# A change to a kernel

A Trainium2 kernel in Tile for eight cores. Each change is traced through the code before it is run; then its result is given, and at the end why.

## The inputs

From the reference program:

~~~python
kernel_name = 'mk_adj_preln_d2_adj_r2_659172'
_drawn_inputs = setup_float32
def setup_float32(seed: int=0):
    np.random.seed(seed)
    _w = jnp.asarray
    def _rec_inputs():
        import jax
        import jax.numpy as jnp
        _gk = jax.random.key(0)
        x = -0.0005207 + 1.001 * jax.random.normal(jax.random.fold_in(_gk, 1), (8192, 128), jnp.float32)
        _a = jax.random.bernoulli(jax.random.fold_in(_gk, 2), 0.00195312, (8192, 8192))
        _a = jnp.logical_or(_a, jnp.swapaxes(_a, -1, -2))
        _a = jnp.logical_or(_a, jnp.eye(8192, dtype=bool))
        _af = _a.astype(jnp.float32)
        adj = _af
        return (x, adj)
    x, adj = _rec_inputs()
    def _L0_gnn_setup():
        import jax, jax.numpy as jnp
        import numpy as np
        N = 4096
        D = 128
        ALPHA = 0.2
        NEG_INF = -9000000000000000.0
        key = jax.random.key(0)
        k1, k2, k3, k4, k5, k6 = jax.random.split(key, 6)
        inputs = jax.random.normal(k1, (N, D), dtype=jnp.float32)
        adj = (jax.random.uniform(k2, (N, N)) < 32.0 / N).astype(jnp.float32)
        adj = jnp.maximum(adj, jnp.eye(N, dtype=jnp.float32))
        cmt_weight = jax.random.uniform(k3, (N, 1), dtype=jnp.float32)
        W = jax.random.normal(k4, (D, D), dtype=jnp.float32) * (1.0 / np.sqrt(D))
        a1 = jax.random.normal(k5, (D, 1), dtype=jnp.float32) * 0.1
        a2 = jax.random.normal(k6, (D, 1), dtype=jnp.float32) * 0.1
        return {'inputs': inputs, 'adj': adj, 'cmt_weight': cmt_weight, 'W': W, 'a1': a1, 'a2': a2}
    _L0_gnn_all = _L0_gnn_setup()
    _L0_gnn_in = {k: v for k, v in _L0_gnn_all.items() if k in ('cmt_weight', 'W', 'a1', 'a2')}
    del _L0_gnn_all
    def _L1_gnn_setup():
        import jax, jax.numpy as jnp
        import numpy as np
        N = 10000
        D = 128
        F = 128
        K = F // 8
        key = jax.random.key(0)
        k1, k2, k3, k4, k5 = jax.random.split(key, 5)
        h = jax.random.normal(k1, (N, D), dtype=jnp.float32)
        adj = jax.random.uniform(k2, (N, N), dtype=jnp.float32)
        W1 = jax.random.normal(k3, (D, K), dtype=jnp.float32) * 0.05
        W2 = jax.random.normal(k4, (K, D, F), dtype=jnp.float32) * 0.05
        b = jax.random.normal(k5, (K, F), dtype=jnp.float32) * 0.05
        return {'h': h, 'adj': adj, 'W1': W1, 'W2': W2, 'b': b}
    _L1_gnn_all = _L1_gnn_setup()
    _L1_gnn_in = {k: v for k, v in _L1_gnn_all.items() if k in ('W1', 'W2', 'b')}
    del _L1_gnn_all
    return {'x': x, 'adj': adj, 'L0_gnn_cmt_weight': _L0_gnn_in['cmt_weight'], 'L0_gnn_W': _L0_gnn_in['W'], 'L0_gnn_a1': _L0_gnn_in['a1'], 'L0_gnn_a2': _L0_gnn_in['a2'], 'L1_gnn_W1': _L1_gnn_in['W1'], 'L1_gnn_W2': _L1_gnn_in['W2'], 'L1_gnn_b': _L1_gnn_in['b']}
def setup_float32(seed=0):
    import zlib
    import numpy as np
    out = dict(_drawn_inputs(seed))
    spreads = {}
    factors = {'L0_gnn_a1': 6.427, 'L1_gnn_b': 6.357}
    for name, (base, spread) in spreads.items():
        noise = np.random.default_rng([zlib.crc32(name.encode()), seed]).standard_normal(out[name].shape)
        drawn = base * np.exp(spread * noise) if base else spread * noise
        out[name] = jnp.asarray(drawn.astype(out[name].dtype))
    for name, factor in factors.items():
        out[name] = (out[name] * factor).astype(out[name].dtype)
    return out
def setup_inputs():
    return {k: jnp.asarray(v).astype(jnp.bfloat16) for k, v in setup_float32(0).items()}
~~~

## The kernel

This version passes the check below.

~~~python
from contextlib import ExitStack
from concourse import mybir
from concourse.masks import make_identity
BF = mybir.dt.bfloat16
F32 = mybir.dt.float32
A = mybir.AluOpType
AF = mybir.ActivationFunctionType
GROUPS = [list(range(8))]
R = 1024
D = 128
K = 16
EPS = 1e-5
TINY = 1e-32
SHIFT = 24.0
BIG = 2.0 ** 126
def input_shard_spec():
    rows = ("core_a", "core_b", "hbm")
    return {"x": (rows, None), "adj": (rows, None)}
def kernel(tc, ins, outs):
    nc = tc.nc
    x, adj, out = ins["x"], ins["adj"], outs[0]
    W, a1, a2 = ins["L0_gnn_W"], ins["L0_gnn_a1"], ins["L0_gnn_a2"]
    W1, W2, b = ins["L1_gnn_W1"], ins["L1_gnn_W2"], ins["L1_gnn_b"]
    units = [(r, th * 4 + j) for th in range(2) for r in range(8) for j in range(4)]
    NU = len(units)
    with ExitStack() as st:
        st.enter_context(tc.manual_schedule())
        cp = st.enter_context(tc.sbuf_pool(name="const", bufs=1))
        wp = st.enter_context(tc.sbuf_pool(name="work", bufs=2))
        sc = st.enter_context(tc.sbuf_pool(name="scratch", bufs=1))
        adjp = st.enter_context(tc.sbuf_pool(name="adjt", bufs=1))
        tp_ = st.enter_context(tc.psum_pool(name="tps", bufs=4))
        accp = st.enter_context(tc.psum_pool(name="accps", bufs=1))
        NNAT, NP, NM = 5, 5, 4
        POFF, MOFF = NNAT * 2048, (NNAT + NP) * 2048
        NQ = 64
        nat = {}
        def load(q):
            th, r, Tq = q // 32, (q // 4) % 8, q % 4
            t = sc.tile([128, 2, 512], BF, name=f"nat{q}", offset=(q % NNAT) * 2048)
            j0 = r * R + th * 512
            nc.sync.dma_start(out=t[:], in_=adj[Tq * 256:(Tq + 1) * 256, j0:j0 + 512].rearrange("(p s) j -> p s j", s=2))
            nat[q] = t
        xs = cp.tile([128, 8, D], BF, name="xs", tag="xs")
        xr = x[:, :].rearrange("(T p s) d -> p T s d", p=128, s=2)
        for g in range(2):
            nc.sync.dma_start(out=xs[:, 4 * g:4 * g + 4, :].rearrange("p (T s) d -> p T s d", s=2), in_=xr[:, 2 * g:2 * g + 2])
        Wext = cp.tile([128, 128], BF, name="Wext")
        nc.scalar.dma_start(out=Wext[:], in_=W[:, :])
        a12 = cp.tile([128, 2], BF, name="a12")
        nc.scalar.dma_start(out=a12[:, 1:2], in_=a2[:, :])
        nc.scalar.dma_start(out=a12[:, 0:1], in_=a1[:, :])
        nc.scalar.preload_act_table_set("natural_log_exp_and_others")
        for q in range(NNAT):
            load(q)
        ident = cp.tile([128, 128], BF, name="ident")
        make_identity(nc, ident[:])
        W1s = cp.tile([128, K], BF, name="W1s")
        nc.gpsimd.dma_start(out=W1s[:], in_=W1[:, :])
        W2s = cp.tile([128, K, 128], BF, name="W2s")
        nc.gpsimd.dma_start(out=W2s[:], in_=W2[:, :, :].rearrange("k c f -> c k f"))
        bs = cp.tile([K, 128], BF, name="bs")
        nc.gpsimd.dma_start(out=bs[:], in_=b[:, :])
        eps_t = cp.tile([128, 1], F32, name="eps_t")
        nc.vector.memset(eps_t[:], EPS)
        sh_t = cp.tile([128, 1], F32, name="sh_t")
        nc.vector.memset(sh_t[:], -SHIFT)
        tiny = cp.tile([128, 128], BF, name="tiny")
        nc.vector.memset(tiny[:], TINY)
        mine = cp.tile([128, 9, 130], BF, name="mine", tag="m1")
        nc.vector.memset(mine[:, 8, 128:130], 8.0)
        Wp = cp.tile([128, 8, 9, 130], BF, name="Wp", tag="gather")
        c1 = tc.collective(replica_groups=GROUPS, shared_outs=[Wp[:]], sems=2)
        cc1 = c1.__enter__()
        adjT = {}
        msk = {}
        Pt = {}
        def T(q):
            th, r, Tq = q // 32, (q // 4) % 8, q % 4
            if Tq == 0:
                adjT[r, th] = adjp.tile([128, 4, R], BF, name=f"aT{q}")
            ps = tp_.tile([128, 4, 256], BF, name="pT", tag="t")
            for j in range(4):
                for i in range(2):
                    c = (j // 2) * 256 + j % 2
                    nc.tensor.transpose(ps[:, j, i * 128:(i + 1) * 128], nat[q][:, i, c:c + 255:2], ident[:])
            nc.scalar.copy(adjT[r, th][:, :, Tq * 256:(Tq + 1) * 256], ps[:])
            if q + NNAT < NQ:
                load(q + NNAT)
        def aT(r, jt, lo, hi):
            return adjT[r, jt // 4][:, jt % 4, lo:hi]
        def mask_src(u):
            r, jt = units[u]
            return adjT[r, jt // 4][:, jt % 4, :]
        def mask_buf(u):
            msk[u] = sc.tile([128, R], BF, name=f"msk{u}", offset=MOFF + (u % NM) * 2048)
            return msk[u]
        def M_act(u):
            nc.scalar.activation(mask_buf(u)[:], mask_src(u), AF.Relu, scale=BIG)
        def XMP(u, act_m, pool_p):
            r, jt = units[u]
            P = sc.tile([128, R], BF, name=f"P{u}", offset=POFF + (u % NP) * 2048)
            nc.vector.tensor_scalar(P[:], Rb[:], Wp[:, r, jt, 129:130], None, op0=A.max)
            if not act_m:
                nc.vector.tensor_scalar(mask_buf(u)[:], mask_src(u), 0.0, None, op0=A.is_gt)
            eng = nc.gpsimd if pool_p else nc.vector
            eng.tensor_tensor(P[:], P[:], msk[u][:], op=A.min if act_m else A.mult)
            Pt[u] = P
        accs = [accp.tile([128, 3 if g < 2 else 2, 129], F32, name=f"acc0_{g}", tag=f"a{g}") for g in range(3)]
        def acc0(ib):
            return accs[ib // 3][:, ib % 3, :]
        def MM(u):
            r, jt = units[u]
            for ib in range(8):
                nc.tensor.matmul(acc0(ib), Pt[u][:, ib * 128:(ib + 1) * 128], Wp[:, r, jt, 0:129],
                                 start=(u == 0 and ib % 3 == 0), stop=False, skip_group_check=True)
        def ln_stats(src, nt):
            stats = wp.tile([128, nt, 6], F32, name="stats", tag="st")
            mv = wp.tile([128, nt, 2], F32, name="mv", tag="mv")
            rstd = wp.tile([128, nt], F32, name="rstd", tag="rs")
            for t in range(nt):
                nc.vector.bn_stats(stats[:, t, :], src(t))
            for t in range(nt):
                nc.vector.bn_aggr(mv[:, t, :], stats[:, t, :])
            nc.scalar.activation(rstd[:], mv[:, :, 1], AF.Ln, bias=eps_t[:, 0:1])
            nc.scalar.activation(rstd[:], rstd[:], AF.Exp, scale=-0.5)
            return mv, rstd
        def ln_norm(src, nt, mv, rstd):
            hn = wp.tile([128, nt, D], BF, name="hn", tag="hn")
            for t in range(nt):
                nc.vector.tensor_scalar(hn[:, t, :], src(t), mv[:, t, 0:1], rstd[:, t:t + 1], op0=A.subtract, op1=A.mult)
            return hn
        def ln_T(hn, nt, dst):
            ps = tp_.tile([128, nt * 128], BF, name="ph", tag="t")
            for t in range(nt):
                nc.tensor.transpose(ps[:, t * 128:(t + 1) * 128], hn[:, t, :], ident[:])
            nc.scalar.activation(dst, ps[:], AF.Relu)
        hT = wp.tile([128, R], BF, name="hT", tag="hT", bufs=1)
        vq = cp.tile([128, 8], F32, name="vq")
        def proj(g):
            ps = tp_.tile([128, 4, 128], F32, name="pwh", tag="t")
            pf = tp_.tile([128, 4], F32, name="pf", tag="t")
            for t in range(4):
                nc.tensor.matmul(pf[:, t:t + 1], hT[:, (4 * g + t) * 128:(4 * g + t + 1) * 128], w2c[:], start=(t == 0), stop=(t == 3), skip_group_check=True)
            for t in range(4):
                nc.tensor.matmul(ps[:, t, :], hT[:, (4 * g + t) * 128:(4 * g + t + 1) * 128], Wext[:], start=(t == 0), stop=(t == 3), skip_group_check=True)
            nc.scalar.activation(vq[:, 4 * g:4 * g + 4], pf[:], AF.Exp, scale=0.2)
            nc.scalar.activation(mine[:, 4 * g:4 * g + 4, 129:130].rearrange("p a b -> p (a b)"), pf[:], AF.Exp, scale=0.8, bias=sh_t[:, 0:1])
            nc.vector.tensor_tensor(mine[:, 4 * g:4 * g + 4, 0:128], ps[:], vq[:, 4 * g:4 * g + 4].unsqueeze(2).to_broadcast([128, 4, 128]), op=A.mult)
            nc.vector.tensor_copy(mine[:, 4 * g:4 * g + 4, 128:129].rearrange("p a b -> p (a b)"), vq[:, 4 * g:4 * g + 4])
        def bcast(cc, sem, dst, src):
            return cc.remote_dma_broadcast_einops(dst, src, remote_sem=sem, repeat="R p t f -> S p R t f")
        s0 = lambda t: xs[:, t, :]
        s1 = lambda t: xs[:, 4 + t, :]
        mv0, rs0 = ln_stats(s0, 4)
        psw = tp_.tile([128, 128], BF, name="psw", tag="t")
        nc.tensor.transpose(psw[:], Wext[:], ident[:])
        WT = cp.tile([128, 128], BF, name="WT")
        nc.vector.tensor_copy(WT[:], psw[:])
        T(0)
        hn0 = ln_norm(s0, 4, mv0, rs0)
        mv1, rs1 = ln_stats(s1, 4)
        psa = tp_.tile([128, 2], F32, name="psa", tag="t")
        nc.tensor.matmul(psa[:], WT[:], a12[:], start=True, stop=True)
        ln_T(hn0, 4, hT[:, 0:512])
        w2c = cp.tile([128, 1], BF, name="w2c")
        nc.vector.tensor_copy(w2c[:], psa[:, 1:2])
        w1bc = cp.tile([128, 128], BF, name="w1bc")
        nc.vector.tensor_copy(w1bc[:], psa[:, 0:1].to_broadcast([128, 128]))
        hn1 = ln_norm(s1, 4, mv1, rs1)
        proj(0)
        inc0 = bcast(cc1, cc1.sems[0], Wp[:, :, 0:4, :], mine[:, 0:4, :])
        T(1)
        ln_T(hn1, 4, hT[:, 512:1024])
        proj(1)
        pse = tp_.tile([128, 128], F32, name="pse", tag="t")
        for t in range(8):
            nc.tensor.matmul(pse[:], hT[:, t * 128:(t + 1) * 128], Wext[:], start=(t == 0), stop=(t == 7))
        nc.vector.tensor_copy(mine[:, 8, 0:128], pse[:])
        inc1 = bcast(cc1, cc1.sems[1], Wp[:, :, 4:9, :], mine[:, 4:9, :])
        Rb = cp.tile([128, R], BF, name="Rb")
        for g in range(2):
            ps = tp_.tile([128, 512], F32, name="pr", tag="t")
            nc.tensor.matmul(ps[:], w1bc[:], hT[:, g * 512:(g + 1) * 512], start=True, stop=True)
            nc.scalar.activation(Rb[:, g * 512:(g + 1) * 512], ps[:], AF.Exp, scale=-0.8, bias=sh_t[:, 0:1])
            nc.vector.tensor_scalar(Rb[:, g * 512:(g + 1) * 512], Rb[:, g * 512:(g + 1) * 512], 1.0, None, op0=A.min)
        cc1.wait_inc(cc1.sems[0], inc0, acquire=[Wp[:, :, 0:4, :]])
        cc1.wait_inc(cc1.sems[1], inc1, acquire=[Wp[:, :, 4:9, :]])
        esum = cp.tile([128, 129], BF, name="esum")
        x1 = cp.tile([128, 8, D], F32, name="x1", tag="m1")
        kinds, mm_at = {}, {}
        for u in range(NU):
            pool_p = u % 2 == 1 and u < NU - 2
            act_m = not pool_p and u >= NU - 12
            kinds[u] = (act_m, pool_p)
            mm_at.setdefault(u + (3 if pool_p else 1), []).append(u)
        nT = 2
        AHEAD = 8
        while nT < AHEAD:
            T(nT)
            nT += 1
        for s in range(NU + 2):
            while nT < min(NQ, s + AHEAD + 1):
                T(nT)
                nT += 1
            if s + 1 < NU and kinds[s + 1][0]:
                M_act(s + 1)
            if s < NU:
                XMP(s, *kinds[s])
            if s == 2:
                with nc.allow_low_precision(reason="uniform weights of rows with no neighbour"):
                    nc.vector.tensor_reduce(esum[:], Wp[:, :, 8, 0:129].rearrange("p r f -> p f r"), axis=mybir.AxisListType.X, op=A.add)
            for m in mm_at.get(s, []):
                MM(m)
        for ib in range(8):
            nc.tensor.matmul(acc0(ib), tiny[:], esum[:], start=False, stop=True, skip_group_check=True)
        c1.__exit__(None, None, None)
        Xp = cp.tile([128, 4, 8, 2, 128], BF, name="Xp", tag="gather")
        og = sc.tile([128, 8, 8, D], BF, name="og", offset=0)
        c2 = tc.collective(replica_groups=GROUPS, shared_outs=[Xp[:], og[:]], sems=8)
        cc2 = c2.__enter__()
        nodeT, h2T, px, Gs, sends = {}, {}, {}, {}, {}
        def front(g):
            ts = (2 * g, 2 * g + 1)
            rec = wp.tile([128, 2], F32, name="rec", tag="rec")
            for n, ib in enumerate(ts):
                nc.vector.reciprocal(rec[:, n:n + 1], acc0(ib)[:, 128:129])
            for n, ib in enumerate(ts):
                nc.scalar.activation(x1[:, ib, :], acc0(ib)[:, 0:128], AF.Relu, scale=rec[:, n:n + 1])
            v = x1[:, 2 * g:2 * g + 2, :]
            nc.vector.tensor_tensor(v, v, xs[:, 2 * g:2 * g + 2, :], op=A.add)
            xv = lambda t: x1[:, 2 * g + t, :]
            mv, rstd = ln_stats(xv, 2)
            hn = ln_norm(xv, 2, mv, rstd)
            h2T[g] = wp.tile([128, 256], BF, name="h2T", tag="h2T", bufs=4)
            ln_T(hn, 2, h2T[g][:])
        def node(g):
            ps = tp_.tile([K, 256], F32, name="pn", tag="t")
            nc.tensor.matmul(ps[:], W1s[:], h2T[g][:], start=True, stop=True)
            nodeT[g] = cp.tile([K, 256], BF, name=f"nodeT{g}")
            nc.scalar.copy(nodeT[g][:], ps[:])
            px[g] = accp.tile([128, 2, 128], F32, name=f"px{g}", tag=("d", "a2")[g % 2])
        def bc(g, k):
            pb = tp_.tile([128, 256], F32, name="pb", tag="t")
            nc.tensor.matmul(pb[:], W1s[:, k:k + 1].to_broadcast([128, 128]), h2T[g][:], start=True, stop=True)
            G = wp.tile([128, 256], BF, name="G", tag="G", bufs=4)
            nc.scalar.copy(G[:], pb[:])
            nc.vector.tensor_tensor(G[:], G[:], h2T[g][:], op=A.mult)
            Gs[g, k] = G
        def gm(g, k):
            for i in range(2):
                nc.tensor.matmul(px[g][:, i, :], Gs[g, k][:, i * 128:(i + 1) * 128], W2s[:, k, :],
                                 start=(k == 0 and i == 0), stop=(k == K - 1), skip_group_check=True)
        def send(g):
            mx = wp.tile([128, 2, 128], BF, name="mx", tag="mx")
            nc.scalar.copy(mx[:], px[g][:])
            sends[g] = bcast(cc2, cc2.sems[g], Xp[:, g], mx[:])
        acc1 = []
        def l1(g, ib, r):
            if not acc1:
                acc1.extend(accp.tile([128, 4, 128], F32, name=f"acc1_{i}", tag=f"a{i}") for i in range(2))
            for i in range(2):
                nc.tensor.matmul(acc1[ib // 4][:, ib % 4, :], aT(r, 2 * g + i, ib * 128, (ib + 1) * 128), Xp[:, g, r, i, :],
                                 start=(g == 0 and r == 0 and i == 0 and ib % 4 == 0), stop=False, skip_group_check=True)
        LAG = 2
        seq = [(g, k) for g in range(4) for k in range(K)]
        front(0)
        front(1)
        for n in range(len(seq) + LAG):
            if n < len(seq):
                g, k = seq[n]
                if k == 0:
                    node(g)
                if g == 0 and k in (4, 10):
                    front(2 + k // 8)
                bc(g, k)
            if n >= LAG:
                g, k = seq[n - LAG]
                gm(g, k)
                if k == K - 1:
                    send(g)
        for g in range(3):
            cc2.wait_inc(cc2.sems[g], sends[g], acquire=[Xp[:, g]])
            for ib in range(8):
                for r in range(8):
                    l1(g, ib, r)
        cc2.wait_inc(cc2.sems[3], sends[3], acquire=[Xp[:, 3]])
        mo = cp.tile([128, 8, D], BF, name="mo", tag="xs")
        for pc in range(4):
            for ib in (2 * pc, 2 * pc + 1):
                nc.tensor.matmul(acc1[ib // 4][:, ib % 4, :], nodeT[pc][:, (ib % 2) * 128:(ib % 2 + 1) * 128], bs[:], start=False, stop=False, skip_group_check=True)
                for r in range(8):
                    l1(3, ib, r)
            lo = (2 * pc) % 4
            nc.vector.scalar_tensor_tensor(mo[:, 2 * pc:2 * pc + 2, :], acc1[pc // 2][:, lo:lo + 2, :], 0.0, x1[:, 2 * pc:2 * pc + 2, :], op0=A.max, op1=A.add)
            inc = bcast(cc2, cc2.sems[4 + pc], og[:, :, 2 * pc:2 * pc + 2, :], mo[:, 2 * pc:2 * pc + 2, :])
            cc2.wait_inc(cc2.sems[4 + pc], inc, acquire=[og[:, :, 2 * pc:2 * pc + 2, :]])
        c2.__exit__(None, None, None)
        for pc in range(4):
            o = out[:, :].rearrange("(r T p s) d -> T p r (s d)", r=8, p=128, s=2)[pc]
            for g, eng in enumerate((nc.sync, nc.scalar)):
                eng.dma_start(out=o[:, 4 * g:4 * g + 4, :], in_=og[:, 4 * g:4 * g + 4, 2 * pc:2 * pc + 2, :].rearrange("p r s d -> p r (s d)"))
~~~

## The check

Each version is built for the chip and then run in the instruction-level simulator with its race detector on. The run must end, and the outputs must be finite and agree with the reference within bounds. A version can fail by a data race, a semaphore race, a deadlock, NaN or inf, wrong values, a read of memory that it has not written, or a refusal by the build. The simulator fills memory that was never written with NaN and refuses most reads of bytes that still belong to an earlier tile. Tile gives a tile its slot at its first write; tiles of one tag take their slots in the order in which the code first writes them, while other ready work may be reordered; a deadlock over slots is found when the kernel is built.

## Change 1, to the kernel above

~~~diff
--- before.py
+++ after.py
@@ -9,6 +9,10 @@
 R = 1024
 D = 128
 K = 16
+NA = 6
+NB = 2
+WA = NA * 128
+WB = NB * 128
 EPS = 1e-5
 TINY = 1e-32
 SHIFT = 24.0
@@ -21,32 +25,35 @@
     x, adj, out = ins["x"], ins["adj"], outs[0]
     W, a1, a2 = ins["L0_gnn_W"], ins["L0_gnn_a1"], ins["L0_gnn_a2"]
     W1, W2, b = ins["L1_gnn_W1"], ins["L1_gnn_W2"], ins["L1_gnn_b"]
-    units = [(r, th * 4 + j) for th in range(2) for r in range(8) for j in range(4)]
-    NU = len(units)
+    unitsA = [(r, (th * 4 + j, th * 4 + j + 1), 0, WA) for th in range(2) for r in range(8) for j in (0, 2)]
+    unitsB = [(r, tuple(range(4 * th, 4 * th + 4)), WA, WB) for th in range(2) for r in range(8)]
+    units = unitsA + unitsB
+    NUA, NU = len(unitsA), len(units)
     with ExitStack() as st:
         st.enter_context(tc.manual_schedule())
         cp = st.enter_context(tc.sbuf_pool(name="const", bufs=1))
         wp = st.enter_context(tc.sbuf_pool(name="work", bufs=2))
-        sc = st.enter_context(tc.sbuf_pool(name="scratch", bufs=1))
+        natp = st.enter_context(tc.sbuf_pool(name="nat", bufs=1))
         adjp = st.enter_context(tc.sbuf_pool(name="adjt", bufs=1))
-        tp_ = st.enter_context(tc.psum_pool(name="tps", bufs=4))
+        ep = st.enter_context(tc.sbuf_pool(name="ew", bufs=1))
+        tp_ = st.enter_context(tc.psum_pool(name="tps", bufs=1))
         accp = st.enter_context(tc.psum_pool(name="accps", bufs=1))
-        NNAT, NP, NM = 5, 5, 4
-        POFF, MOFF = NNAT * 2048, (NNAT + NP) * 2048
+        NNAT = 9
         NQ = 64
         nat = {}
         def load(q):
             th, r, Tq = q // 32, (q // 4) % 8, q % 4
-            t = sc.tile([128, 2, 512], BF, name=f"nat{q}", offset=(q % NNAT) * 2048)
+            t = natp.tile([128, 2, 512], BF, name=f"nat{q}", offset=(q % NNAT) * 2048)
             j0 = r * R + th * 512
             nc.sync.dma_start(out=t[:], in_=adj[Tq * 256:(Tq + 1) * 256, j0:j0 + 512].rearrange("(p s) j -> p s j", s=2))
             nat[q] = t
         xs = cp.tile([128, 8, D], BF, name="xs", tag="xs")
         xr = x[:, :].rearrange("(T p s) d -> p T s d", p=128, s=2)
+        Wext = cp.tile([128, 128], BF, name="Wext")
         for g in range(2):
+            if g == 1:
+                nc.sync.dma_start(out=Wext[:], in_=W[:, :])
             nc.sync.dma_start(out=xs[:, 4 * g:4 * g + 4, :].rearrange("p (T s) d -> p T s d", s=2), in_=xr[:, 2 * g:2 * g + 2])
-        Wext = cp.tile([128, 128], BF, name="Wext")
-        nc.scalar.dma_start(out=Wext[:], in_=W[:, :])
         a12 = cp.tile([128, 2], BF, name="a12")
         nc.scalar.dma_start(out=a12[:, 1:2], in_=a2[:, :])
         nc.scalar.dma_start(out=a12[:, 0:1], in_=a1[:, :])
@@ -56,11 +63,12 @@
         ident = cp.tile([128, 128], BF, name="ident")
         make_identity(nc, ident[:])
         W1s = cp.tile([128, K], BF, name="W1s")
-        nc.gpsimd.dma_start(out=W1s[:], in_=W1[:, :])
         W2s = cp.tile([128, K, 128], BF, name="W2s")
-        nc.gpsimd.dma_start(out=W2s[:], in_=W2[:, :, :].rearrange("k c f -> c k f"))
         bs = cp.tile([K, 128], BF, name="bs")
-        nc.gpsimd.dma_start(out=bs[:], in_=b[:, :])
+        def late_loads():
+            nc.sync.dma_start(out=W1s[:], in_=W1[:, :])
+            nc.sync.dma_start(out=W2s[:], in_=W2[:, :, :].rearrange("k c f -> c k f"))
+            nc.sync.dma_start(out=bs[:], in_=b[:, :])
         eps_t = cp.tile([128, 1], F32, name="eps_t")
         nc.vector.memset(eps_t[:], EPS)
         sh_t = cp.tile([128, 1], F32, name="sh_t")
@@ -75,45 +83,68 @@
         adjT = {}
         msk = {}
         Pt = {}
-        def T(q):
+        pT = {}
+        rings = [0]
+        def ring():
+            rings[0] += 1
+            return (rings[0] - 1) % 4
+        def T_pe(q, tag):
             th, r, Tq = q // 32, (q // 4) % 8, q % 4
             if Tq == 0:
                 adjT[r, th] = adjp.tile([128, 4, R], BF, name=f"aT{q}")
-            ps = tp_.tile([128, 4, 256], BF, name="pT", tag="t")
+            ps = tp_.tile([128, 4, 256], BF, name="pT", tag=tag)
             for j in range(4):
                 for i in range(2):
                     c = (j // 2) * 256 + j % 2
                     nc.tensor.transpose(ps[:, j, i * 128:(i + 1) * 128], nat[q][:, i, c:c + 255:2], ident[:])
-            nc.scalar.copy(adjT[r, th][:, :, Tq * 256:(Tq + 1) * 256], ps[:])
+            pT[q] = ps
+        def T_evac(q, evac=nc.scalar.copy):
+            th, r, Tq = q // 32, (q // 4) % 8, q % 4
+            evac(adjT[r, th][:, :, Tq * 256:(Tq + 1) * 256], pT[q][:])
+        def T(q, evac=nc.scalar.copy):
+            T_pe(q, f"t{ring()}")
+            T_evac(q, evac)
             if q + NNAT < NQ:
                 load(q + NNAT)
         def aT(r, jt, lo, hi):
             return adjT[r, jt // 4][:, jt % 4, lo:hi]
+        def unit_view(t, u):
+            r, jts, lo, w = units[u]
+            return t[:, 0:len(jts) * w].rearrange("p (a b) -> p a b", b=w)
         def mask_src(u):
-            r, jt = units[u]
-            return adjT[r, jt // 4][:, jt % 4, :]
-        def mask_buf(u):
-            msk[u] = sc.tile([128, R], BF, name=f"msk{u}", offset=MOFF + (u % NM) * 2048)
-            return msk[u]
-        def M_act(u):
-            nc.scalar.activation(mask_buf(u)[:], mask_src(u), AF.Relu, scale=BIG)
-        def XMP(u, act_m, pool_p):
-            r, jt = units[u]
-            P = sc.tile([128, R], BF, name=f"P{u}", offset=POFF + (u % NP) * 2048)
-            nc.vector.tensor_scalar(P[:], Rb[:], Wp[:, r, jt, 129:130], None, op0=A.max)
-            if not act_m:
-                nc.vector.tensor_scalar(mask_buf(u)[:], mask_src(u), 0.0, None, op0=A.is_gt)
-            eng = nc.gpsimd if pool_p else nc.vector
-            eng.tensor_tensor(P[:], P[:], msk[u][:], op=A.min if act_m else A.mult)
-            Pt[u] = P
-        accs = [accp.tile([128, 3 if g < 2 else 2, 129], F32, name=f"acc0_{g}", tag=f"a{g}") for g in range(3)]
+            r, jts, lo, w = units[u]
+            return adjT[r, jts[0] // 4][:, jts[0] % 4:jts[0] % 4 + len(jts), lo:lo + w]
+        POFF, MOFF, USZ = 0, 4 * 3072, 3072
+        def u_ts(u, n, slot):
+            r, jts, lo, w = units[u]
+            if n == 0:
+                Pt[u] = ep.tile([128, 1536], BF, name=f"P{u}", offset=POFF + slot * USZ)
+            nc.vector.tensor_scalar(Pt[u][:, n * w:(n + 1) * w], Rb[:, lo:lo + w], Wp[:, r, jts[n], 129:130], None, op0=A.max)
+        def u_mask(u, act, slot):
+            msk[u] = ep.tile([128, 1536], BF, name=f"msk{u}", offset=MOFF + slot * USZ)
+            if act:
+                nc.scalar.activation(unit_view(msk[u], u), mask_src(u), AF.Relu, scale=BIG)
+            else:
+                nc.vector.tensor_scalar(unit_view(msk[u], u), mask_src(u), 0.0, None, op0=A.is_gt)
+        def u_tt(u, act, pool):
+            r, jts, lo, w = units[u]
+            nw = len(jts) * w
+            (nc.gpsimd if pool else nc.vector).tensor_tensor(Pt[u][:, 0:nw], Pt[u][:, 0:nw], msk[u][:, 0:nw], op=A.min if act else A.mult)
+        accA = [accp.tile([128, 3, 129], F32, name=f"acc0_{g}", tag=f"a{g}") for g in range(2)]
+        accB = accp.tile([128, 2, 129], F32, name="acc0_2", tag="b")
         def acc0(ib):
-            return accs[ib // 3][:, ib % 3, :]
+            return accA[ib // 3][:, ib % 3, :] if ib < NA else accB[:, ib - NA, :]
+        started = set()
         def MM(u):
-            r, jt = units[u]
-            for ib in range(8):
-                nc.tensor.matmul(acc0(ib), Pt[u][:, ib * 128:(ib + 1) * 128], Wp[:, r, jt, 0:129],
-                                 start=(u == 0 and ib % 3 == 0), stop=False, skip_group_check=True)
+            r, jts, lo, w = units[u]
+            for n, jt in enumerate(jts):
+                for i in range(w // 128):
+                    ib = lo // 128 + i
+                    bank = ib // 3
+                    nc.tensor.matmul(acc0(ib), Pt[u][:, n * w + i * 128:n * w + (i + 1) * 128], Wp[:, r, jt, 0:129],
+                                     start=bank not in started, stop=False, skip_group_check=True)
+                    started.add(bank)
+        hno = iter((0, 1))
         def ln_stats(src, nt):
             stats = wp.tile([128, nt, 6], F32, name="stats", tag="st")
             mv = wp.tile([128, nt, 2], F32, name="mv", tag="mv")
@@ -122,24 +153,28 @@
                 nc.vector.bn_stats(stats[:, t, :], src(t))
             for t in range(nt):
                 nc.vector.bn_aggr(mv[:, t, :], stats[:, t, :])
+            return mv, rstd
+        def ln_rstd(mv, rstd):
             nc.scalar.activation(rstd[:], mv[:, :, 1], AF.Ln, bias=eps_t[:, 0:1])
             nc.scalar.activation(rstd[:], rstd[:], AF.Exp, scale=-0.5)
-            return mv, rstd
         def ln_norm(src, nt, mv, rstd):
-            hn = wp.tile([128, nt, D], BF, name="hn", tag="hn")
+            if nt == 4:
+                hn = ep.tile([128, nt, D], BF, name="hn", offset=MOFF + USZ + next(hno) * 1024)
+            else:
+                hn = wp.tile([128, nt, D], BF, name="hn", tag="hn")
             for t in range(nt):
                 nc.vector.tensor_scalar(hn[:, t, :], src(t), mv[:, t, 0:1], rstd[:, t:t + 1], op0=A.subtract, op1=A.mult)
             return hn
         def ln_T(hn, nt, dst):
-            ps = tp_.tile([128, nt * 128], BF, name="ph", tag="t")
+            ps = tp_.tile([128, nt * 128], BF, name="ph", tag=f"t{ring()}")
             for t in range(nt):
                 nc.tensor.transpose(ps[:, t * 128:(t + 1) * 128], hn[:, t, :], ident[:])
             nc.scalar.activation(dst, ps[:], AF.Relu)
-        hT = wp.tile([128, R], BF, name="hT", tag="hT", bufs=1)
+        hT = ep.tile([128, R], BF, name="hT", offset=MOFF + 2 * USZ)
         vq = cp.tile([128, 8], F32, name="vq")
         def proj(g):
-            ps = tp_.tile([128, 4, 128], F32, name="pwh", tag="t")
-            pf = tp_.tile([128, 4], F32, name="pf", tag="t")
+            ps = tp_.tile([128, 4, 128], F32, name="pwh", tag=f"t{ring()}")
+            pf = tp_.tile([128, 4], F32, name="pf", tag=f"t{ring()}")
             for t in range(4):
                 nc.tensor.matmul(pf[:, t:t + 1], hT[:, (4 * g + t) * 128:(4 * g + t + 1) * 128], w2c[:], start=(t == 0), stop=(t == 3), skip_group_check=True)
             for t in range(4):
@@ -153,148 +188,292 @@
         s0 = lambda t: xs[:, t, :]
         s1 = lambda t: xs[:, 4 + t, :]
         mv0, rs0 = ln_stats(s0, 4)
-        psw = tp_.tile([128, 128], BF, name="psw", tag="t")
+        ln_rstd(mv0, rs0)
+        mv1, rs1 = ln_stats(s1, 4)
+        ln_rstd(mv1, rs1)
+        psw = tp_.tile([128, 128], BF, name="psw", tag=f"t{ring()}")
         nc.tensor.transpose(psw[:], Wext[:], ident[:])
         WT = cp.tile([128, 128], BF, name="WT")
         nc.vector.tensor_copy(WT[:], psw[:])
         T(0)
         hn0 = ln_norm(s0, 4, mv0, rs0)
-        mv1, rs1 = ln_stats(s1, 4)
-        psa = tp_.tile([128, 2], F32, name="psa", tag="t")
+        psa = tp_.tile([128, 2], F32, name="psa", tag=f"t{ring()}")
         nc.tensor.matmul(psa[:], WT[:], a12[:], start=True, stop=True)
         ln_T(hn0, 4, hT[:, 0:512])
         w2c = cp.tile([128, 1], BF, name="w2c")
         nc.vector.tensor_copy(w2c[:], psa[:, 1:2])
+        hn1 = ln_norm(s1, 4, mv1, rs1)
         w1bc = cp.tile([128, 128], BF, name="w1bc")
         nc.vector.tensor_copy(w1bc[:], psa[:, 0:1].to_broadcast([128, 128]))
-        hn1 = ln_norm(s1, 4, mv1, rs1)
         proj(0)
         inc0 = bcast(cc1, cc1.sems[0], Wp[:, :, 0:4, :], mine[:, 0:4, :])
-        T(1)
         ln_T(hn1, 4, hT[:, 512:1024])
+        T(1, nc.vector.tensor_copy)
         proj(1)
-        pse = tp_.tile([128, 128], F32, name="pse", tag="t")
+        T(2)
+        pse = tp_.tile([128, 128], F32, name="pse", tag=f"t{ring()}")
         for t in range(8):
             nc.tensor.matmul(pse[:], hT[:, t * 128:(t + 1) * 128], Wext[:], start=(t == 0), stop=(t == 7))
         nc.vector.tensor_copy(mine[:, 8, 0:128], pse[:])
         inc1 = bcast(cc1, cc1.sems[1], Wp[:, :, 4:9, :], mine[:, 4:9, :])
         Rb = cp.tile([128, R], BF, name="Rb")
         for g in range(2):
-            ps = tp_.tile([128, 512], F32, name="pr", tag="t")
+            ps = tp_.tile([128, 512], F32, name="pr", tag=f"t{ring()}")
             nc.tensor.matmul(ps[:], w1bc[:], hT[:, g * 512:(g + 1) * 512], start=True, stop=True)
             nc.scalar.activation(Rb[:, g * 512:(g + 1) * 512], ps[:], AF.Exp, scale=-0.8, bias=sh_t[:, 0:1])
             nc.vector.tensor_scalar(Rb[:, g * 512:(g + 1) * 512], Rb[:, g * 512:(g + 1) * 512], 1.0, None, op0=A.min)
         cc1.wait_inc(cc1.sems[0], inc0, acquire=[Wp[:, :, 0:4, :]])
         cc1.wait_inc(cc1.sems[1], inc1, acquire=[Wp[:, :, 4:9, :]])
         esum = cp.tile([128, 129], BF, name="esum")
-        x1 = cp.tile([128, 8, D], F32, name="x1", tag="m1")
-        kinds, mm_at = {}, {}
-        for u in range(NU):
-            pool_p = u % 2 == 1 and u < NU - 2
-            act_m = not pool_p and u >= NU - 12
-            kinds[u] = (act_m, pool_p)
-            mm_at.setdefault(u + (3 if pool_p else 1), []).append(u)
-        nT = 2
-        AHEAD = 8
-        while nT < AHEAD:
-            T(nT)
-            nT += 1
-        for s in range(NU + 2):
-            while nT < min(NQ, s + AHEAD + 1):
-                T(nT)
-                nT += 1
-            if s + 1 < NU and kinds[s + 1][0]:
-                M_act(s + 1)
-            if s < NU:
-                XMP(s, *kinds[s])
-            if s == 2:
-                with nc.allow_low_precision(reason="uniform weights of rows with no neighbour"):
-                    nc.vector.tensor_reduce(esum[:], Wp[:, :, 8, 0:129].rearrange("p r f -> p f r"), axis=mybir.AxisListType.X, op=A.add)
-            for m in mm_at.get(s, []):
-                MM(m)
-        for ib in range(8):
-            nc.tensor.matmul(acc0(ib), tiny[:], esum[:], start=False, stop=True, skip_group_check=True)
-        c1.__exit__(None, None, None)
-        Xp = cp.tile([128, 4, 8, 2, 128], BF, name="Xp", tag="gather")
-        og = sc.tile([128, 8, 8, D], BF, name="og", offset=0)
-        c2 = tc.collective(replica_groups=GROUPS, shared_outs=[Xp[:], og[:]], sems=8)
-        cc2 = c2.__enter__()
-        nodeT, h2T, px, Gs, sends = {}, {}, {}, {}, {}
-        def front(g):
+        x1 = None
+        nodeT, h2T, px, Gs, sends, rec, lnst, hns, tmp, mxs = {}, {}, {}, {}, {}, {}, {}, {}, {}, {}
+        KK = K // 2
+        state = {}
+        acc1 = []
+        ops = []
+        class Op:
+            def __init__(self, eng, dur, prio, fn, deps=(), acq=None, reads=(), lat=None):
+                self.eng, self.dur, self.prio, self.fn, self.acq, self.reads = eng, dur, prio, fn, acq, reads
+                self.deps = [d for d in deps if d is not None]
+                self.lat = {"PE": 0.25, "ACT": 0.17, "DVE": 0.14, "POOL": 0.16, "NET": 0.0, "SP": 2.1}[eng] if lat is None else lat
+                self.start = self.end = self.slot = None
+                self.left = 0
+                for o in reads:
+                    o.left += 1
+                ops.append(self)
+        def schedule(free_at, slots):
+            free = dict(free_at)
+            pool = {c: [(0.0, i) for i in range(n)] for c, n in slots.items()}
+            todo = list(ops)
+            order = []
+            while todo:
+                best = {}
+                for o in todo:
+                    if any(d.end is None for d in o.deps) or (o.acq and not pool[o.acq]):
+                        continue
+                    t = max([free[o.eng]] + [d.end + (d.lat if d.eng != o.eng else 0.0) for d in o.deps])
+                    if o.acq:
+                        t = max(t, min(pool[o.acq])[0])
+                    k = best.get(o.eng)
+                    if k is None:
+                        best[o.eng] = [t, [(t, o)]]
+                    else:
+                        k[0] = min(k[0], t)
+                        k[1].append((t, o))
+                eng, (t0, cand) = min(best.items(), key=lambda e: e[1][0])
+                t, o = min((c for c in cand if c[0] <= t0 + 0.02), key=lambda c: -c[1].prio)
+                o.start, o.end = t, t + o.dur
+                if o.acq:
+                    e = min(pool[o.acq])
+                    pool[o.acq].remove(e)
+                    o.slot = e[1]
+                free[eng] = o.end
+                for w in o.reads:
+                    w.left -= 1
+                    w.last = max(getattr(w, "last", 0.0), o.end + o.lat)
+                    if w.left == 0:
+                        pool[w.acq].append((w.last, w.slot))
+                order.append(o)
+                todo.remove(o)
+            return sorted(order, key=lambda o: o.start)
+        evac_op = {}
+        loads = {}
+        for q in range(NQ):
+            if q < 3:
+                evac_op[q] = None
+                continue
+            if q >= NNAT + 3:
+                loads[q] = Op("SP", 0.79, 900 - q, lambda q=q: load(q), deps=[loads["pe", q - NNAT]])
+            t = Op("PE", 0.57, 600 - q, None, deps=[loads.get(q)], acq="t")
+            loads["pe", q] = t
+            t.fn = lambda q=q, t=t: T_pe(q, f"t{t.slot}")
+            evac_op[q] = Op("ACT", 0.93, 600 - q, lambda q=q: T_evac(q), deps=[t], reads=[t])
+        lateW = Op("SP", 3.0, 0, late_loads, deps=[loads[NQ - 1]])
+        Wdep = {}
+        for th, t in ((0, 14.5), (1, 18.5)):
+            Wdep[th] = Op("NET", 0.0, 0, lambda: None)
+            Wdep[th].end = t
+            ops.remove(Wdep[th])
+        mmA, mmB = [], []
+        for u, (r, jts, lo, w) in enumerate(units):
+            isA = u < NUA
+            n = u if isA else u - NUA
+            th = jts[0] // 4
+            g4 = 4 * (th * 8 + r)
+            src = [evac_op[g4 + i] for i in ((0, 1, 2) if isA else (3,))]
+            pool = n % 2 == 1 and (n < NUA - 1 if isA else n < 14)
+            act = not pool and (not isA or n >= NUA - 2)
+            pr = 900 - n if isA else 500 - n
+            gate = [] if isA else [mmA[-4]]
+            t1 = Op("DVE", 0.36 if isA else 0.22, pr, None, deps=[Wdep[th]] + gate, acq="P")
+            t1.fn = lambda u=u, t=t1: u_ts(u, 0, t.slot)
+            ts = [t1] + [Op("DVE", 0.36 if isA else 0.22, pr, lambda u=u, i=i: u_ts(u, i, None), deps=[t1]) for i in range(1, len(jts))]
+            nw = len(jts) * w
+            m = Op("ACT" if act else "DVE", 0.1 + nw * 0.00083 if act else 0.09 + nw * 0.00026, pr, None, deps=src + [t1], acq="m")
+            m.fn = lambda u=u, m=m, a=act: u_mask(u, a, m.slot)
+            t = Op("POOL" if pool else "DVE", nw * 0.00203 if pool else 0.1 + nw * 0.00053, pr, lambda u=u, a=act, p=pool: u_tt(u, a, p), deps=ts + [m], reads=[m])
+            mm = Op("PE", 0.07 * nw / 128, pr, lambda u=u: MM(u), deps=[t], reads=[t1])
+            (mmA if isA else mmB).append(mm)
+        def f_esum():
+            ps = tp_.tile([128, 129], F32, name="pes", tag=f"t{es.slot}")
+            for r in range(8):
+                nc.tensor.matmul(ps[:], ident[:], Wp[:, r, 8, 0:129], start=(r == 0), stop=(r == 7))
+            state["pes"] = ps
+        es = Op("PE", 0.57, 610, f_esum, deps=[mmA[20]], acq="t")
+        es2 = Op("ACT", 0.25, 1000, lambda: nc.scalar.copy(esum[:], state["pes"][:]), deps=[es], reads=[es])
+        def f_cx():
+            c1.__exit__(None, None, None)
+            state["Xp"] = [natp.tile([128, 8, 2, 128], BF, name=f"Xp{g}", offset=4096 * g) for g in range(4)]
+            state["cx"] = tc.collective(replica_groups=GROUPS, shared_outs=[t[:] for t in state["Xp"]], sems=4)
+            state["cc"] = state["cx"].__enter__()
+        cxop = Op("POOL", 0.5, 2000, f_cx, deps=[loads["pe", NQ - 1], mmA[-6]])
+        xalloc = []
+        def f_tiny(ts):
+            def f():
+                for ib in ts:
+                    nc.tensor.matmul(acc0(ib), tiny[:], esum[:], start=False, stop=True, skip_group_check=True)
+                if not xalloc:
+                    xalloc.append(cp.tile([128, 8, D], F32, name="x1", tag="m1"))
+            return f
+        def warm(n, prio, deps, tag):
+            def f():
+                wt = accp.tile([128, 512], F32, name="warm", tag=tag)
+                for _ in range(n):
+                    nc.tensor.matmul(wt[:], ident[:], Rb[:, 0:512], start=True, stop=True)
+            return Op("PE", 0.28 * n, prio, f, deps=deps)
+        tinyA = Op("PE", 0.42, 1000, f_tiny(range(6)), deps=mmA + [es2])
+        tinyB = Op("PE", 0.14, 1000, f_tiny(range(6, 8)), deps=mmB + [es2])
+        arrive, l1ops, node_op = {}, [], {}
+        relu_op = {}
+        pxe = {}
+        def xv(g):
+            return xalloc[0][:, 2 * g:2 * g + 2, :]
+        def build_chain(g):
+            pr = 1000 + 10 * (3 - g)
             ts = (2 * g, 2 * g + 1)
-            rec = wp.tile([128, 2], F32, name="rec", tag="rec")
-            for n, ib in enumerate(ts):
-                nc.vector.reciprocal(rec[:, n:n + 1], acc0(ib)[:, 128:129])
-            for n, ib in enumerate(ts):
-                nc.scalar.activation(x1[:, ib, :], acc0(ib)[:, 0:128], AF.Relu, scale=rec[:, n:n + 1])
-            v = x1[:, 2 * g:2 * g + 2, :]
-            nc.vector.tensor_tensor(v, v, xs[:, 2 * g:2 * g + 2, :], op=A.add)
-            xv = lambda t: x1[:, 2 * g + t, :]
-            mv, rstd = ln_stats(xv, 2)
-            hn = ln_norm(xv, 2, mv, rstd)
-            h2T[g] = wp.tile([128, 256], BF, name="h2T", tag="h2T", bufs=4)
-            ln_T(hn, 2, h2T[g][:])
-        def node(g):
-            ps = tp_.tile([K, 256], F32, name="pn", tag="t")
-            nc.tensor.matmul(ps[:], W1s[:], h2T[g][:], start=True, stop=True)
-            nodeT[g] = cp.tile([K, 256], BF, name=f"nodeT{g}")
-            nc.scalar.copy(nodeT[g][:], ps[:])
-            px[g] = accp.tile([128, 2, 128], F32, name=f"px{g}", tag=("d", "a2")[g % 2])
-        def bc(g, k):
-            pb = tp_.tile([128, 256], F32, name="pb", tag="t")
-            nc.tensor.matmul(pb[:], W1s[:, k:k + 1].to_broadcast([128, 128]), h2T[g][:], start=True, stop=True)
-            G = wp.tile([128, 256], BF, name="G", tag="G", bufs=4)
-            nc.scalar.copy(G[:], pb[:])
-            nc.vector.tensor_tensor(G[:], G[:], h2T[g][:], op=A.mult)
-            Gs[g, k] = G
-        def gm(g, k):
-            for i in range(2):
-                nc.tensor.matmul(px[g][:, i, :], Gs[g, k][:, i * 128:(i + 1) * 128], W2s[:, k, :],
-                                 start=(k == 0 and i == 0), stop=(k == K - 1), skip_group_check=True)
-        def send(g):
-            mx = wp.tile([128, 2, 128], BF, name="mx", tag="mx")
-            nc.scalar.copy(mx[:], px[g][:])
-            sends[g] = bcast(cc2, cc2.sems[g], Xp[:, g], mx[:])
-        acc1 = []
+            tiny_op = tinyA if g < 3 else tinyB
+            def f_recip():
+                rec[g] = wp.tile([128, 2], F32, name="rec", tag="rec")
+                for n, ib in enumerate(ts):
+                    nc.vector.reciprocal(rec[g][:, n:n + 1], acc0(ib)[:, 128:129])
+            def f_relu():
+                for n, ib in enumerate(ts):
+                    nc.scalar.activation(xalloc[0][:, ib, :], acc0(ib)[:, 0:128], AF.Relu, scale=rec[g][:, n:n + 1])
+            def f_add():
+                nc.vector.tensor_tensor(xv(g), xv(g), xs[:, 2 * g:2 * g + 2, :], op=A.add)
+            def f_stats():
+                lnst[g] = ln_stats(lambda t: xalloc[0][:, 2 * g + t, :], 2)
+            def f_norm():
+                hns[g] = ln_norm(lambda t: xalloc[0][:, 2 * g + t, :], 2, *lnst[g])
+            def f_T():
+                tmp[g] = tp_.tile([128, 256], BF, name="ph", tag=f"t{oT.slot}")
+                for t in range(2):
+                    nc.tensor.transpose(tmp[g][:, t * 128:(t + 1) * 128], hns[g][:, t, :], ident[:])
+            def f_h2():
+                h2T[g] = cp.tile([128, 256], BF, name=f"h2T{g}")
+                nc.scalar.activation(h2T[g][:], tmp[g][:], AF.Relu)
+            def f_node():
+                state["pn", g] = tp_.tile([K, 256], F32, name="pn", tag=f"t{on.slot}")
+                nc.tensor.matmul(state["pn", g][:], W1s[:], h2T[g][:], start=True, stop=True)
+            def f_nodecp():
+                nT = cp.tile([K, 256], BF, name=f"nodeT{g}")
+                nc.scalar.copy(nT[:], state["pn", g][:])
+                nodeT[ts[0]], nodeT[ts[1]] = nT[:, 0:128], nT[:, 128:256]
+            o1 = Op("DVE", 0.16, pr, f_recip, deps=[tiny_op])
+            relu_op[g] = Op("ACT", 0.52, pr, f_relu, deps=[o1])
+            o2 = Op("DVE", 0.36, pr, f_add, deps=[relu_op[g]])
+            o3 = Op("DVE", 0.72, pr, f_stats, deps=[o2])
+            o4 = Op("ACT", 0.45, pr, lambda: ln_rstd(*lnst[g]), deps=[o3])
+            o5 = Op("DVE", 0.54, pr, f_norm, deps=[o4])
+            oT = Op("PE", 0.2, pr, f_T, deps=[o5], acq="t")
+            oh = Op("ACT", 0.28, pr, f_h2, deps=[oT], reads=[oT])
+            on = Op("PE", 0.14, pr - 5, f_node, deps=[oh, lateW], acq="t")
+            oc = Op("ACT", 0.28, pr - 50, f_nodecp, deps=[on], reads=[on])
+            node_op[g] = oc
+            if g < 3:
+                pxo = Op("PE", 0.0, pr, lambda: None, deps=[oh] + ([pxe[0]] if g == 2 else []), acq="t" if g == 1 else None, lat=0.0)
+            else:
+                pxo = Op("PE", 0.0, pr, lambda: None, deps=[oh, relu_op[3]], lat=0.0)
+            def px_tile():
+                if g == 1:
+                    return tp_.tile([128, 2, 128], F32, name="px1", tag=f"t{pxo.slot}")
+                return accp.tile([128, 2, 128], F32, name=f"px{g}", tag="b" if g == 3 else "d")
+            bcs, cps, gms = [], [], []
+            for k2 in range(KK):
+                def f_bc(k2=k2):
+                    pb = tp_.tile([128, 2, 256], F32, name="pb", tag=f"t{bcs[k2].slot}")
+                    for i in range(2):
+                        k = 2 * k2 + i
+                        nc.tensor.matmul(pb[:, i, :], W1s[:, k:k + 1].to_broadcast([128, 128]), h2T[g][:], start=(i == 0), stop=(i == 1), skip_group_check=True)
+                    state["pb", g, k2] = pb
+                def f_cp(k2=k2):
+                    sl = cps[k2].slot
+                    if sl == 0:
+                        G = natp.tile([128, 2, 256], BF, name=f"G{g}{k2}", offset=17408)
+                    else:
+                        G = wp.tile([128, 2, 256], BF, name=f"G{g}{k2}", tag=f"G{sl}", bufs=1)
+                    nc.scalar.copy(G[:], state["pb", g, k2][:])
+                    Gs[g, k2] = G
+                def f_mul(k2=k2):
+                    nc.vector.tensor_tensor(Gs[g, k2][:], Gs[g, k2][:], h2T[g][:].unsqueeze(1).to_broadcast([128, 2, 256]), op=A.mult)
+                def f_gm(k2=k2):
+                    if k2 == 0:
+                        px[g] = px_tile()
+                    for i in range(2):
+                        k = 2 * k2 + i
+                        for t in range(2):
+                            nc.tensor.matmul(px[g][:, t, :], Gs[g, k2][:, i, t * 128:(t + 1) * 128], W2s[:, k, :],
+                                             start=(k == 0 and t == 0), stop=(k == K - 1), skip_group_check=True)
+                b_ = Op("PE", 0.28, pr - 1, f_bc, deps=[oh, lateW], acq="t")
+                c_ = Op("ACT", 0.5, pr - 1, f_cp, deps=[b_, cxop], acq="G", reads=[b_])
+                m_ = Op("DVE", 0.35, pr - 1, f_mul, deps=[c_])
+                g_ = Op("PE", 0.29, pr, f_gm, deps=[m_, pxo] + gms[-1:], reads=[c_])
+                bcs.append(b_)
+                cps.append(c_)
+                gms.append(g_)
+            def f_mx():
+                mxs[g] = natp.tile([128, 2, 128], BF, name=f"mx{g}", offset=16384 + g % 2 * 512)
+                nc.scalar.copy(mxs[g][:], px[g][:])
+            pxe[g] = Op("ACT", 0.28, pr, f_mx, deps=gms, reads=[pxo] if g == 1 else [])
+            def f_send():
+                sends[g] = bcast(state["cc"], state["cc"].sems[g], state["Xp"][g][:], mxs[g][:])
+            sd = Op("POOL", 0.1, 1500, f_send, deps=[pxe[g], cxop])
+            arrive[g] = Op("NET", 5.5, 0, lambda: state["cc"].wait_inc(state["cc"].sems[g], sends[g], acquire=[state["Xp"][g][:]]), deps=[sd])
         def l1(g, ib, r):
             if not acc1:
                 acc1.extend(accp.tile([128, 4, 128], F32, name=f"acc1_{i}", tag=f"a{i}") for i in range(2))
             for i in range(2):
-                nc.tensor.matmul(acc1[ib // 4][:, ib % 4, :], aT(r, 2 * g + i, ib * 128, (ib + 1) * 128), Xp[:, g, r, i, :],
-                                 start=(g == 0 and r == 0 and i == 0 and ib % 4 == 0), stop=False, skip_group_check=True)
-        LAG = 2
-        seq = [(g, k) for g in range(4) for k in range(K)]
-        front(0)
-        front(1)
-        for n in range(len(seq) + LAG):
-            if n < len(seq):
-                g, k = seq[n]
-                if k == 0:
-                    node(g)
-                if g == 0 and k in (4, 10):
-                    front(2 + k // 8)
-                bc(g, k)
-            if n >= LAG:
-                g, k = seq[n - LAG]
-                gm(g, k)
-                if k == K - 1:
-                    send(g)
+                bank = ("L1", ib // 4)
+                nc.tensor.matmul(acc1[ib // 4][:, ib % 4, :], aT(r, 2 * g + i, ib * 128, (ib + 1) * 128), state["Xp"][g][:, r, i, :],
+                                 start=bank not in started, stop=False, skip_group_check=True)
+                started.add(bank)
+        warm(6, 990, [tinyA], "d")
+        for g in range(4):
+            build_chain(g)
         for g in range(3):
-            cc2.wait_inc(cc2.sems[g], sends[g], acquire=[Xp[:, g]])
             for ib in range(8):
-                for r in range(8):
-                    l1(g, ib, r)
-        cc2.wait_inc(cc2.sems[3], sends[3], acquire=[Xp[:, 3]])
+                for hf in range(2):
+                    def f(g=g, ib=ib, hf=hf):
+                        for r in range(4 * hf, 4 * hf + 4):
+                            l1(g, ib, r)
+                    Op("PE", 0.57, 100 - 10 * g - ib, f, deps=[arrive[g], relu_op[2]])
+        for o in schedule({"PE": 12.0, "ACT": 12.5, "DVE": 13.2, "POOL": 12.0, "NET": 0.0, "SP": 18.0}, {"t": 4, "P": 4, "m": 3, "G": 3}):
+            o.fn()
+        x1 = xalloc[0]
+        state["cx"].__exit__(None, None, None)
+        og = cp.tile([128, 8, 8, D], BF, name="og", tag="gather")
+        c2 = tc.collective(replica_groups=GROUPS, shared_outs=[og[:]], sems=4)
+        cc2 = c2.__enter__()
         mo = cp.tile([128, 8, D], BF, name="mo", tag="xs")
         for pc in range(4):
             for ib in (2 * pc, 2 * pc + 1):
-                nc.tensor.matmul(acc1[ib // 4][:, ib % 4, :], nodeT[pc][:, (ib % 2) * 128:(ib % 2 + 1) * 128], bs[:], start=False, stop=False, skip_group_check=True)
+                nc.tensor.matmul(acc1[ib // 4][:, ib % 4, :], nodeT[ib], bs[:], start=False, stop=False, skip_group_check=True)
                 for r in range(8):
                     l1(3, ib, r)
             lo = (2 * pc) % 4
             nc.vector.scalar_tensor_tensor(mo[:, 2 * pc:2 * pc + 2, :], acc1[pc // 2][:, lo:lo + 2, :], 0.0, x1[:, 2 * pc:2 * pc + 2, :], op0=A.max, op1=A.add)
-            inc = bcast(cc2, cc2.sems[4 + pc], og[:, :, 2 * pc:2 * pc + 2, :], mo[:, 2 * pc:2 * pc + 2, :])
-            cc2.wait_inc(cc2.sems[4 + pc], inc, acquire=[og[:, :, 2 * pc:2 * pc + 2, :]])
+            inc = bcast(cc2, cc2.sems[pc], og[:, :, 2 * pc:2 * pc + 2, :], mo[:, 2 * pc:2 * pc + 2, :])
+            cc2.wait_inc(cc2.sems[pc], inc, acquire=[og[:, :, 2 * pc:2 * pc + 2, :]])
         c2.__exit__(None, None, None)
         for pc in range(4):
             o = out[:, :].rearrange("(r T p s) d -> T p r (s d)", r=8, p=128, s=2)[pc]
~~~

### Trace

1. The diff in order:
   - Constants NA, NB, WA=768, WB=256.
   - Units split into 32 A units (2 column tiles, rows 0..767) and 16 B units (4 column tiles, rows 768..1023).
   - `scratch` becomes `natp` (9 x 2048) and `ep`. `tps` becomes tags t0..t3 with bufs=1.
   - Wext, W1s, W2s and bs load on sync, the last three late.
   - T splits into `T_pe`/`T_evac`; P and mask tiles are 3072 bytes in 4 + 3 slots; accumulators use tags a0, a1, b.
   - LN statistics split from `ln_rstd`; hn and hT move into mask slots 1 and 2.
   - A Python list scheduler emits the main body; esum becomes eight matmuls.
   - c1 exits early; Xp becomes four tiles over nat; og takes tag "gather" in a third collective.

2. Space. PSUM holds t0..t3, a0, a1, b and d: eight banks, each tile at most 2048 bytes.
   - `const` in bytes: xs 2048, Wext 256, a12 32, ident 256, W1s 32, W2s 4096, bs 256, eps 32, shift 32, tiny 256, m1 4096, gather 18720, WT 256, w2c 32, w1bc 256, vq 32, Rb 2048, esum 288, h2T 2048, nodeT 2048. Sum 37120.
   - `work`: 192+64+64+1024+64+2048 = 3456. nat 18432, adjt 16 x 8192 = 131072, ew 7 x 3072 = 21504.
   - Total 211584. The Trainium skill's SBUF page gives 224 KiB minus 16 KiB of scratch, about 208 KiB. It fits, with about 1,200 bytes left.

3. Preamble ring: psw t0, pT0 t1, psa t2, ph t3, pwh t0, pf t1, ph t2, pT1 t3, pwh t0, pf t1, pT2 t2, pse t3, pr t0, t1. Does a second holder wait on a later reader? psa's readers `w2c` and `w1bc` are both emitted before the second `ln_T` takes t2. Every other reuse follows its evacuation too. hn at 15360 and 16384 and hT at 18432 lie in mask slots 1 and 2; their last readers, `pr` included, precede the first scheduled mask. No cycle.

4. Nat slots. T(0..2) issue load(9..11). In the list, load 12 depends on `loads["pe", 3]`, and load 63 on pe 54; each same-slot predecessor is transposed before the new load is emitted. The evacuated columns match the masks: A needs Tq 0,1,2 = 0..767, B needs Tq 3 = 768..1023, with g4 = 4(8th+r) matching load's q. For th=1, r=7, g4=60.

5. Unit arithmetic. Unit 0: jts (0,1), w=768, P columns 0..1535, mask `[:,0:2,0:768]`. Unit 32: jts 0..3, w=256, P columns 0..1023. MM slices `n*w+i*128` with ib = lo/128+i: A gives 0..5, B gives 6,7. Bits are cleared once per bank through `started`, in emission order, so the first matmul of each later column overwrites and the rest add. This is the `first_mm` idiom of the Trainium skill's PSUM page. The L1 banks use keys ("L1", 0/1), and the bias matmuls come without start after g=0..2. Sums are complete.

6. Emission order. `sorted(order, key=o.start)` is stable, and each dependency ends no later than its dependant starts; zero-duration ops are picked after their predecessors. An acquirer's time is at least the last reader's end plus latency. So a P, m, t or G slot is rewritten only after its readers are emitted.

7. Can the Python scheduler run out of candidates? pxo1 needs a t slot and g_1 waits on it. It shares `oh` with the b_1 ops and has priority 1020 against 1019, so it takes its slot first. Group 2 waits for pxe[0]; group 0's copies outrank it for G. Candidates remain.

8. Tag d: warm, px0, px2. warm is ready at tinyA with priority 990, long before gm of group 0, which needs the whole LN chain; px2 follows pxe[0]. Tag b: px3 follows relu_op[3] and its reciprocal. Tags a0, a1: l1 follows relu_op[2] and an arrival, while relu 0 and 1 outrank relu 2 on ACT. No accumulator is replaced under a reader.

9. The two-slot tags st, mv, rs: would stats of group 2 precede norm of group 0 on VectorE? That would be a cycle, since `mv` of group 2 needs the slot norm 0 frees. From tinyA at 0: reciprocals .25-.73, relu0 .55-1.07, add0 1.24-1.60, stats0 to 2.32, add1 to 2.68, stats1 to 3.40. `ln_rstd` 0 runs 2.46-2.91, so norm0 is ready at 3.08 and goes at 3.40. If ACT begins a .95 mask at 2.11, norm0 is ready at 3.68; add2 fills until 3.76 and norm0 still precedes stats2. A mask starting just before 2.46 could reverse it, but waiting masks start when ACT frees at 2.11. Group 3 waits on tinyB, later still. Probably safe; the exact times depend on the full list. The rec tag has relu0 depending only on recip0, so no cycle arises there.

10. c1 exits after mmA[-6] while B units still read Wp. Is Wp usable after exit? The tile is replaced only by og at the end, after every MM, and og itself is read after `c2.__exit__` in the passing form. Xp lies at 0..16383, mx at 16384..17407, G slot 0 at 17408..18431, over nat slots released by pe 63, on which cxop depends. mx2 reuses mx0's bytes and carries a tracked dependency on the send. The collective's entry covers peers; its internals are not printed.

11. Arrival waits. Each `wait_inc` follows its own send, has its own semaphore per g, and precedes the l1 reads. All four are emitted before `state["cx"].__exit__`. The third collective has four pc semaphores, each waited in its own iteration. No wait can be met by another group's increment.

12. Operands. Pool's `tensor_tensor` calls get only SBUF P and mask tiles. esum is an identity matmul into fp32 then a bf16 copy, and is written before tinyA and tinyB via es2. W1s, W2s and bs are written by lateW before `on` and `b_`; bs is read last. PSUM is touched by PE, ACT and DVE alone. The x1 tile is created in tinyA before any relu, and mine's broadcasts precede it.

13. Forecast: nothing certain fails. Residual risks are the tight space, step 9's ordering and the early c1 exit. The riskiest new access is Xp over the nat slots, closed by `deps=[loads["pe", NQ - 1], mmA[-6]]`. A pass is expected.

Verdict before the run: it passes the check (chance of passing: 71 in 100).

### Result

The version passed the check.

## Why change 1 passed

A near version deadlocked:

~~~text
concourse.bass_interp.DeadlockException: Deadlock detected!
Tile pb_1929 (needed by I-1930, InstMatmult from kernel.py::407) is waiting for a slot of tag 't1' of pool 'tps' (bufs=1); all of that tag's slots are held by px1_1909.
If the tiles on a line above must be live at the same time, raise bufs= for their tag or give some of them another tag.
Core 0, ins I-1931, InstMatmult from kernel.py::407 deadlocked waiting for instruction I-1930, InstMatmult from kernel.py::407 to start in instruction I-1931
Core 0, ins I-1934, InstMatmult from kernel.py::425 deadlocked waiting for instruction I-1931, InstMatmult from kernel.py::407 to start in instruction I-1934
[cut]
~~~

From that version to this one:

~~~diff
--- before.py
+++ after.py
@@ -399,5 +399,5 @@
                     return tp_.tile([128, 2, 128], F32, name="px1", tag=f"t{pxo.slot}")
                 return accp.tile([128, 2, 128], F32, name=f"px{g}", tag="b" if g == 3 else "d")
-            gms = []
+            bcs, cps, gms = [], [], []
             for k2 in range(KK):
                 def f_bc(k2=k2):
@@ -450,6 +450,5 @@
         warm(6, 990, [tinyA], "d")
         for g in range(4):
-            bcs, cps = [], []
-            (lambda g: build_chain(g))(g)
+            build_chain(g)
         for g in range(3):
             for ib in range(8):
~~~

The fragile place is the slot that `f_bc` and `f_cp` read when they run. `build_chain(g)` only records closures; the bodies run later, in `for o in schedule(...)`: `o.fn()`, when all four chains have been built. `tag=f"t{bcs[k2].slot}"` is right only if `bcs` still means that group's own list. In the passing version `bcs, cps, gms = [], [], []` stands inside `build_chain`, so each call keeps its own lists. `k2=k2` binds the index, and `oT`, `on` and `pxo` are locals too.

The near version put `bcs, cps = [], []` in the kernel's loop over g. The name was rebound four times, so at run time every group read the last group's list: the slots planned for group 3. The planner had given each tile a free slot; the tags that `f_bc` and `f_cp` emitted for groups 0 to 2 ignored it. A `pb` therefore asked for `t1` while `px1` held it, as the message says. `px1` is freed only by `pxe[1]`, after the group's `f_gm` matmuls. I-1934, likely one of them, waits for I-1931 and that for I-1930: the PE queue is stuck behind the blocked `pb`. Which group this `pb` belongs to is not printed.

The deciding rule, that a closure looks its name up when called, is Python's; that `bcs` and `cps` were the kernel's names in the near version comes from the diff. The slot conflict comes from the message.

On a chip. No chip run of this version is shown, and a pass in the simulator leaves that open.

The trace in hindsight. The forecast was right. Step 6 carried the slot argument, but it proved only that the planner's slots are free in emission order. It never asked whether `f_bc` and `f_cp` emit the slot planned for their own group, which is the risk the near version shows. Step 7 settled the planner's handling of `pxo`, not the emitted tags. Step 9 rested partly on an estimate of the list's times, and step 10 on unprinted collective internals and a tracked dependency. The pass settles, for the simulator, that step 2's tiles fit, that step 9's cycle does not arise, and that the early exit of c1 is accepted; it does not show the exact spare bytes or times.

To carry over. When a kernel records emission closures and runs them after a Python scheduler, check for each name a closure reads that it still refers to that iteration's object at call time. A correct slot plan does not help if the closure reads another group's slot.
